# A change to a kernel

A Trainium2 kernel in raw Bass. Each change is traced through the code before it is run; then its result is given, and at the end why.

## The inputs

From the reference program:

~~~python
kernel_name = 'mk_vit_tower_d1_tok_img1024_r4_61b719'
~~~

The reference program's inputs, by name, type and shape:

~~~text
x: float32 [64, 3, 96, 96]
L0_tok_ln1_g: float32 [768]
L0_tok_ln1_b: float32 [768]
L0_tok_W_proj: float32 [768, 256]
L0_tok_b_proj: float32 [256]
L0_tok_ln2_g: float32 [256]
L0_tok_ln2_b: float32 [256]
L0_tok_cls_token: float32 [1, 1, 256]
L0_tok_pos_emb: float32 [1, 37, 256]
L0_attn_Wq: float32 [256, 256]
L0_attn_bq: float32 [256]
L0_attn_Wk: float32 [256, 256]
L0_attn_bk: float32 [256]
L0_attn_Wv: float32 [256, 256]
L0_attn_bv: float32 [256]
L0_attn_Wo: float32 [256, 256]
L0_attn_bo: float32 [256]
L0_ffn_rhs: float32 [256, 256]
~~~

## The kernel

This version passes the check below. Parts that the changes do not touch are left out, as marked.

~~~python
from contextlib import ExitStack
import concourse.bass as bass
from concourse import mybir
ALU = mybir.AluOpType
ACT = mybir.ActivationFunctionType
AX = mybir.AxisListType
F32 = mybir.dt.float32
BF16 = mybir.dt.bfloat16
I32 = mybir.dt.int32
P = 128
EPS = 1e-5
INT8_MAX = 127.0
AMAX_FLOOR = 1e-12
ROUND = 12582912.0
RSQRT_SEED = 0x5F3759DF
MASKED = -1e30
def vit_block(nc, x, ln1_g, ln1_b, W_proj, b_proj, ln2_g, ln2_b, cls_token, pos_emb,
              Wq, bq, Wk, bk, Wv, bv, Wo, bo, rhs, c_ident, c_decay, c_even, out):
    B, C, H, W = x.shape
    PS = 16
    NH_, NW = H // PS, W // PS
    NP = NH_ * NW
    T = NP + 1
    D = Wq.shape[0]
    PD = C * PS * PS
    HD = 16
    HEADS = D // HD
    KC = PD // P
    DC = D // P
    HPC = P // (2 * HD)
    HP = HEADS // 2
    VW = 2 * HD + 2
    G = 16
    NG = B // G
    SR = G * NH_
    STRIP = PS * W
    NT_ = G * NP
    TILES = -(-NT_ // P)
    CLS = NT_
    TOK = NT_ + 1
    ROWS = [min(P, TOK - P * t) for t in range(TILES)]
    PROWS = [min(P, NT_ - P * t) for t in range(TILES)]
    CROW = ROWS[-1] - 1
    IB = 2
    NB = G // IB
    JP = 64
    AR = 64 + NP
    SW = DC * 2
    HALF = NT_ // 2
    NX = 2 * KC
    NQK = 4 * DC
    O_BANK, RING, NRING = 4, 5, 3
    O_COL = 512 - HP * VW
    PARTS = ((0, 3), (3, TILES))
    ST = 3
    assert D == 256 and T <= JP and NP <= 64 and NG * G == B and CROW % 32 == 0
    with ExitStack() as ctx:
        def sb(name, shape, dt=F32):
            return ctx.enter_context(nc.sbuf_tensor(name, shape, dt))
        def sem(name):
            return ctx.enter_context(nc.semaphore(name))
        ps = ctx.enter_context(nc.psum_tensor("ps", [P, 8, 512], F32))
# ... lines 63 to 83 left out
        pos = sb("pos", [P, TILES, D])
# ... lines 85 to 91 left out
        xn = sb("xn", [SR, NW, KC, P])
# ... lines 93 to 96 left out
        hn = sb("hn", [P, TILES, D])
        hT = sb("hT", [P, DC, TOK])
        vs = sb("vs", [P, 2, TILES, HP, VW])
        V = sb("V", [P, G, HP, VW])
        Q = sb("Q", [P, DC, NT_])
        KK = sb("KK", [P, DC, G, 2, T])
# ... lines 103 to 108 left out
        after = raw4[:].rearrange("p i c d -> p (i c) d")
        h2 = after[:, 0:TILES, :]
        zq = after[:, TILES:2 * TILES, :]
        zb = sb("zb", [P, TILES, D], BF16)
        qT = sb("qT", [P, TILES, DC, P], BF16)
        fo = zq
        res = sb("res", [P, TILES, D])
        st1 = sb("st1", [P, NW, 2, 6])
        st2, st3, st4 = (sb(f"st{i}", [P, TILES, 2, 3]) for i in (2, 3, 4))
        mv1 = sb("mv1", [P, NW, 2])
        rn = {i: sb(f"rn{i}", [P, 2, NW]) for i in range(1, 5)}
        nw = sb("nw", [P, 3, NW])
        tick = sb("tick", [1, 1])
        tock = sb("tock", [1, 2])
        cm = sb("cm", [P, 2, TILES])
        lsc = sb("lsc", [P, 3, TILES])
        vscr = nc.dram_tensor("vscr", (2, TOK, HP * VW), F32, kind="Internal").ap()
        s_ident = sem("s_ident")
        s_wp = sem("s_wp")
        s_const = sem("s_const")
        s_wT = sem("s_wT")
# ... lines 130 to 132 left out
        s_wg = sem("s_wg")
        s_pos = sem("s_pos")
        s_setup_pool = sem("s_setup_pool")
        s_chain = sem("s_chain")
        s_x = sem("s_x")
        s_ln = [None] + [sem(f"s_ln{i}") for i in range(1, 5)]
        s_xn = sem("s_xn")
        s_xt = sem("s_xt")
        s_xe = sem("s_xe")
        s_xa = sem("s_xa")
        s_pj = sem("s_pj")
        s_y = sem("s_y")
        s_z = sem("s_z")
        s_m = sem("s_m")
        s_h = sem("s_h")
        s_hb = sem("s_hb")
        s_hn = sem("s_hn")
# ... lines 150 to 180 left out
        def out_pieces():
            for t in range(TILES):
                r = 0
                while r < PROWS[t]:
                    i, n = divmod(P * t + r, NP)
                    k = min(NP - n, PROWS[t] - r)
                    yield t, r, i, n, k
                    r += k
        PIECES = list(out_pieces())
        NOUT = len(PIECES) + 1
        def units(kind, *idx):
            return [(kind, i) for i in idx]
        T5 = range(TILES)
        GAPS = [(units("wo", *T5), units("st", 0, 1) + units("qk", 4), units("st", 2, 3) + units("qk", 5)),
                (units("ln1", 0) + units("qk", 6, 7) + units("xn", 0, 1, 2),
                 units("xt", 0, 1) + units("xn", 3) + units("xt", 2),
                 units("xn", 4) + units("xt", 3) + units("xn", 5) + units("xt", 4, 5)),
                (units("xt", 6, 7, 8, 9), units("xt", 10, 11) + units("ln4", 0), units("pj", 0)),
                (units("zq", *T5) + units("pj", 1), units("am", 0, 1), units("pj", 2) + units("am", 2, 3, 4)),
                (units("ln2", 0) + units("z", 0, 1, 2) + units("pj", 3), units("rd", 0), units("pj", 4)),
                (units("ln2", 1) + units("z", 3, 4) + units("qt", 0, 1) + units("ff", 0, 1, 2) + units("qt", 2)
                 + units("ff", 3, 4), units("ln3", 0) + units("hn", 0, 1, 2), []),
                (units("ht", 0, 1, 2) + units("vv", 0, 1), units("ln3", 1) + units("hn", 3, 4) + units("vv", 2),
                 units("qk", 0)),
                (units("qk", 1, 2) + units("ht", 3, 4), units("vv", 3), units("vv", 4) + units("qk", 3))]
        FRONT = [u for u in units("st", 0, 1, 2, 3) + units("ln1", 0) + units("xn", *range(NW)) + units("wg", 0)
                 + units("xt", *range(NX)) + units("pj", 0, 1, 2) + units("pos", 0) + units("ln2", 0)
                 + units("z", 0, 1, 2) + units("pj", 3, 4) + units("ln2", 1) + units("z", 3, 4)
                 + units("weights", 0) + units("ln3", 0) + units("hn", 0, 1, 2) + units("ht", 0, 1, 2)
                 + units("vv", 0, 1, 2) + units("ln3", 1) + units("hn", 3, 4) + units("qk", 0, 1, 2, 3)
                 + units("ht", 3, 4) + units("vv", 3, 4) + units("c0", 0)]
        BACK = units("wo", *T5) + units("ln4", 0) + units("zq", *T5) + units("am", *T5) + units("rd", 0) \
            + units("qt", 0, 1, 2) + units("ff", *T5)
        RING_KINDS = ("wo", "qk", "xt", "pj", "qt", "ff", "ht", "vv", "c0")
        BACK_KINDS = ("wo", "ln4", "zq", "am", "rd", "qt", "ff")
        assert len(GAPS) == NB and TILES == 5 and ST * 4 == 2 * NW
        def late(u):
            return u[0] == "qk" and u[1] >= NQK // 2
        def group_of(u, g):
            return g if late(u) else g - 1 if u[0] in BACK_KINDS else g + 1
        class Segment:
            def __init__(self, gaps, back, front, before):
                def runs(u):
                    return late(u) or (back if u[0] in BACK_KINDS else front)
                self.gaps = [[[u for u in part if runs(u)] for part in gap] for gap in gaps]
                order = [u for gap in self.gaps for part in gap for u in part if u[0] in RING_KINDS]
                ring = before.ring if before else []
                assert len(ring) >= NRING or not before
                self.bank, self.prev = {}, {}
                start = before.next_bank if before else 0
                prior = [(u, -1) for u in ring[-NRING:]]
                line = prior + [(u, 0) for u in order]
# ... lines 233 to 236 left out
        PROLOGUE = Segment([(FRONT, [])], False, True, None)
        FIRST = Segment(GAPS, False, True, PROLOGUE)
        SLOT = Segment(GAPS, True, True, FIRST)
        assert SLOT.next_bank == FIRST.next_bank and SLOT.ring[-NRING:] == FIRST.ring[-NRING:]
        LAST = Segment(GAPS, True, False, SLOT)
        EPILOGUE = Segment([(BACK, [])], True, False, LAST)
        def bcast_rows(vec, n):
            return vec.rearrange("(a d) -> a d", a=1).partition_broadcast(n).rearrange("p a d -> p (a d)")
        IDENT_LOADS = [(ident[:], c_ident), (decay[0:NP, :], c_decay), (even[:], c_even)]
        WP_LOADS = []
# ... lines 247 to 253 left out
        CONST_LOADS = [(g2[:], bcast_rows(ln2_g, P)), (b2[:], bcast_rows(ln2_b, P)), (ob[:], bcast_rows(bo, P)),
                       (h[CROW:CROW + 1, TILES - 1, :], cls_token[0, :, :]),
                       (hb[CROW:CROW + 1, TILES - 1, :], pos_emb[0, 0:1, :])]
        for t, r, i, k0, k in PIECES:
            CONST_LOADS.append((pos[r:r + k, t, :], pos_emb[0, 1 + k0:1 + k0 + k, :]))
        for i, w in enumerate((Wq, Wk, Wv, Wo, rhs)):
            CONST_LOADS.append((raw4[:, i, :, :], w.rearrange("(c p) d -> p c d", p=P)))
        for dst, b in ((bqc, bq), (bkc, bk), (bvc, bv)):
            CONST_LOADS.append((dst[:], b.rearrange("(c p) -> p c", p=P)))
        def after(eng, semaphore, count):
            if not isinstance(count, int) or count > 0:
                eng.wait_ge(semaphore, count)
        def slots(eng, slot):
            slot(0, FIRST)
            with eng.Fori(1, NG - 1) as g:
                slot(g, SLOT)
            slot(NG - 1, LAST)
        CHAIN = 163
        def pt_evac(eng, g, b, c):
            eng.wait_ge(s_pt, g * (NB * DC) + b * DC + c + 1)
            src = ps[:, c, :].rearrange("p (n r) -> p n r", n=HPC)[:, :, 0:AR]
            if c:
                ins = eng.activation(pT[:, c, :, :], src, ACT.Copy)
            else:
                ins = eng.tensor_copy(pT[:, c, :, :], src)
            ins.then_inc(s_pe[c], 1)
        def xt_evac(eng, f, i, bank):
            eng.wait_ge(s_xt, f * NX + i + 1)
            j, k = divmod(i, KC)
            dst = xT[:, k, :].rearrange("p (s j u) -> p j u s", j=2, u=3)[:, j]
            src = ps[:, bank, 0:3 * SR].rearrange("p (u s) -> p u s", u=3)
            if i % 2:
                eng.activation(dst, src, ACT.Copy).then_inc(s_xa, 1)
            else:
                eng.tensor_copy(dst, src).then_inc(s_xe, 1)
        @block.sync
        def _(sp):
            for dst, src in IDENT_LOADS:
                sp.dma_start(dst, src).then_inc(s_ident, 16)
            for dst, src in WP_LOADS:
                sp.dma_start(dst, src, allow_slow_non_contiguous=True).then_inc(s_wp, 16)
            for dst, src in CONST_LOADS:
                sp.dma_start(dst, src, allow_slow_non_contiguous=True).then_inc(s_const, 16)
            def values(f):
                after(sp, s_vld, f * 64)
                sp.wait_ge(s_ve, f * (2 * TILES) + 2 * TILES)
                full = P * (TILES - 1)
                for e in range(2):
                    sp.dma_start(vscr[e, 0:full, :].rearrange("(t p) n -> p t n", p=P),
                                 vs[:, e, 0:TILES - 1, :, :].rearrange("p t a b -> p t (a b)")).then_inc(s_vst, 16)
                    sp.dma_start(vscr[e, full:TOK, :],
                                 vs[0:ROWS[-1], e, TILES - 1, :, :].rearrange("p a b -> p (a b)")).then_inc(s_vst, 16)
            def results(g):
                for t in range(TILES):
                    sp.wait_ge(s_res, g * TILES + t + 2)
                    for tt, r, i, k0, k in PIECES:
                        if tt == t:
                            sp.dma_start(out[bass.ds(g * G + i, 1), 1 + k0:1 + k0 + k, :].rearrange("a n d -> (a n) d"),
                                         res[r:r + k, t, :]).then_inc(s_out, 16)
                sp.dma_start(out[bass.ds(g * G, G), 0:1, :].rearrange("i a d -> a i d"),
                             res[CROW:CROW + 1, TILES - 1, :].unsqueeze(1).to_broadcast([1, G, D])
                             ).then_inc(s_out, 16)
            def slot(g, seg):
                if seg is not FIRST:
                    results(g - 1)
                if seg is not LAST:
                    values(g + 1)
            values(0)
            slots(sp, slot)
            results(NG - 1)
            sp.wait_ge(s_out, NG * NOUT * 16 + 1)
        @block.gpsimd
        def _(pool):
            def load_x(f):
                after(pool, s_xn, f * NW)
                for c in range(C):
                    src = x[bass.ds(f * G, G), c].rearrange("b (h r) w -> b h (r w)", h=NH_)
                    pool.dma_start(xs[:, c, :], src).then_inc(s_x, 16)
            def tokens(f):
                for t in T5:
                    r = PROWS[t]
                    pool.wait_ge(s_z, f * TILES + t + 1)
                    pool.tensor_tensor(y[0:r, t, :], y[0:r, t, :], g2[0:r, :], ALU.mult).then_inc(s_m, 1)
                    pool.wait_ge(s_m, f * TILES + t + 1)
                    pool.tensor_tensor(h[0:r, t, :], y[0:r, t, :], pos[0:r, t, :], ALU.add).then_inc(s_h, 1)
            def residual(g):
                after(pool, s_h2, g * TILES)
                pool.wait_ge(s_h, g * TILES + TILES)
                for t in T5:
                    r = ROWS[t]
                    pool.tensor_tensor(hb[0:r, t, :], h[0:r, t, :], ob[0:r, :], ALU.add).then_inc(s_hb, 1)
            def results(g):
                for t in T5:
                    r = ROWS[t]
                    pool.wait_ge(s_fo, g * TILES + t + 1)
                    pool.wait_ge(s_out, g * (NOUT * 16) + 1)
                    pool.tensor_tensor(res[0:r, t, :], fo[0:r, t, :], h2[0:r, t, :], ALU.add).then_inc(s_res, 1)
            def slot(g, seg):
                if seg is not LAST:
                    load_x(g + 1)
                residual(g)
                if seg is not LAST:
                    tokens(g + 1)
                if seg is not FIRST:
                    results(g - 1)
            load_x(0)
            pool.memset(tock[:, 0:1], 0.0).then_inc(s_out, 1)
            pool.memset(V[:], 0.0).then_inc(s_setup_pool, 1)
            pool.memset(tock[:, 1:2], 0.0).then_inc(s_res, 1)
            pool.memset(vs[:], 0.0).then_inc(s_setup_pool, 1)
            pool.memset(pr_[:], 0.0).then_inc(s_setup_pool, 1)
            pool.wait_ge(s_setup_pool, 3)
            pool.memset(vs[:, 0, :, :, 2 * HD:2 * HD + 1], 1.0).then_inc(s_setup_pool, 1)
            pool.memset(vs[:, 1, :, :, 2 * HD + 1:VW], 1.0).then_inc(s_setup_pool, 1)
            pool.wait_ge(s_pos, 1)
            tokens(0)
            pool.wait_ge(s_ready, 1)
            slots(pool, slot)
            results(NG - 1)
        @block.scalar
        def _(act):
            def normalise(dst, src, n, r, t):
                return act.activation(dst[0:r, t, :], src[0:r, t, :], ACT.Identity, bias=rn[n][0:r, 1, t:t + 1],
                                      scale=rn[n][0:r, 0, t:t + 1])
            def part_ready(f, n, t):
                for p, (lo, _) in enumerate(PARTS):
                    if t == lo:
                        act.wait_ge(s_ln[n], f * len(PARTS) + p + 1)
            def unit(g, u, seg):
                kind, i = u
                bank, f = seg.bank.get(u), group_of(u, g)
                if kind == "xn":
                    if i == 0:
                        act.wait_ge(s_ln[1], f + 1)
                        after(act, s_xt, f * NX)
                    src = xs[:, :, :].rearrange("p c (r w q) -> p w c r q", w=NW, q=PS)[:, i]
                    act.activation(xn[:, i, :, :].rearrange("p (c h) (r q) -> p c (h r) q", c=C, q=PS), src,
                                   ACT.Identity, bias=rn[1][0:SR, 1, i:i + 1],
                                   scale=rn[1][0:SR, 0, i:i + 1]).then_inc(s_xn, 1)
                elif kind == "z":
                    part_ready(f, 2, i)
                    normalise(y, y, 2, PROWS[i], i).then_inc(s_z, 1)
                elif kind == "hn":
                    part_ready(f, 3, i)
                    if i == 0:
                        after(act, s_ht, f * TILES)
                    normalise(hn, h, 3, ROWS[i], i).then_inc(s_hn, 1)
                elif kind == "zq":
                    if i == 0:
                        act.wait_ge(s_ln[4], f + 1)
                    normalise(zq, h2, 4, ROWS[i], i).then_inc(s_zq, 1)
                elif kind == "xt" and i % 2:
                    xt_evac(act, f, i, bank)
                elif kind == "vv":
                    if i == 0:
                        after(act, s_vst, f * 64)
                    r = ROWS[i]
                    act.wait_ge(s_v, f * TILES + i + 1)
                    src = ps[0:r, bank, 0:D].rearrange("p (a e d) -> p a e d", e=2, d=HD)
                    for e in range(2):
                        act.activation(vs[0:r, e, i, :, e * HD:(e + 1) * HD], src[:, :, e, :],
                                       ACT.Copy).then_inc(s_ve, 1)
                elif kind == "qk" and i % 2:
                    j, c = divmod(i // 2, 2)
                    act.wait_ge(s_qk, f * NQK + i + 1)
                    for e in range(2):
                        act.activation(KK[:, c, j * G // 2:(j + 1) * G // 2, e, 1:T],
                                       ps[:, bank, 0:HALF].rearrange("p (i n) -> p i n", n=NP), ACT.Identity,
                                       bias=bkm[:, e, c:c + 1], scale=even[:, e:e + 1]).then_inc(s_ke, 1)
                elif kind == "c0":
                    act.wait_ge(s_c0, 1)
                    act.activation(oT[:, :, CLS], ps[:, bank, 0:DC], ACT.Copy).then_inc(s_c0e, 1)
                    for c in range(DC):
                        for e in range(2):
                            act.activation(KK[:, c, :, e, 0], ps[:, bank, DC + c:DC + c + 1].to_broadcast([P, G]),
                                           ACT.Identity, bias=bkm[:, e, c:c + 1],
                                           scale=even[:, e:e + 1]).then_inc(s_c0e, 1)
                elif kind == "qt":
                    tiles = range(2 * i, min(2 * i + 2, TILES))
                    r = ROWS[tiles[-1]]
                    act.wait_ge(s_qt, f * 3 + i + 1)
                    src = ps[:, bank, 0:2 * P].bitcast(BF16).rearrange("p (t c n) -> p t c n", t=2, c=DC)
                    act.activation(qT[:, tiles[0]:tiles[-1] + 1, :, 0:r], src[:, 0:len(tiles), :, 0:r],
                                   ACT.Copy).then_inc(s_qte, 1)
            def load_values(g):
                after(act, s_pv, g * NB)
                act.wait_ge(s_vst, g * 64 + 64)
                for e in range(2):
                    act.dma_start(V[64 * e + 1:64 * e + 1 + NP, :, :, :].rearrange("p i a b -> p i (a b)"),
                                  vscr[e, 0:NT_, :].rearrange("(i p) n -> p i n", p=NP)).then_inc(s_vld, 16)
                    act.dma_start(V[64 * e:64 * e + 1, :, :, :].rearrange("p i a b -> p i (a b)"),
                                  vscr[e, CLS:TOK, :].unsqueeze(1).to_broadcast([1, G, HP * VW])
                                  ).then_inc(s_vld, 16)
            def slot(g, seg):
                load_values(g)
                for b in range(NB):
                    act.wait_ge(s_sub, g * NB + b + 1)
                    act.activation(pr_[0:AR, :, 0:T], pr_[0:AR, :, 0:T], ACT.Exp).then_inc(s_exp, 1)
                    for u in seg.gaps[b][0]:
                        unit(g, u, seg)
                    pt_evac(act, g, b, 1)
                    for u in seg.gaps[b][1] + seg.gaps[b][2]:
                        unit(g, u, seg)
# ... lines 457 to 464 left out
        def _(pe):
            def drained(u, group):
                kind, i = u
                if kind == "xt":
                    pe.wait_ge(s_xa if i % 2 else s_xe, group * KC + i // 2 + 1)
                elif kind == "pj":
                    pe.wait_ge(s_y, group * TILES + i + 1)
# ... lines 472 to 487 left out
            def unit(g, u, seg):
# ... lines 489 to 495 left out
                if kind == "xt":
                    j, k = divmod(i, KC)
                    if k == 0:
                        pe.wait_ge(s_xn, f * NW + 3 * (j + 1))
                    for w in range(3):
                        mm = pe.transpose(ps[:, bank, w * SR:(w + 1) * SR], xn[:, 3 * j + w, k, :], ident[0:SR, 0:SR])
# ... lines 502 to 590 left out
            def prob_transposes(g, b):
                pe.wait_ge(s_exp, g * NB + b + 1)
                for c in range(DC):
                    for s in range(HPC):
                        n = s * SW + c * 2
                        mm = pe.transpose(ps[:, c, s * P:s * P + AR],
                                          pr_[0:AR, n:n + 2, :].rearrange("p e n -> p (e n)"), ident[0:AR, 0:AR])
                    mm.then_inc(s_pt, 1)
# ... lines 599 to 612 left out
            def out_transposes(g, b):
                pe.wait_ge(s_on, g * NB + b + 1)
                for c in range(DC):
                    mm = pe.transpose(ps[:, O_BANK, c * P:c * P + AR], on[0:AR, c * P:(c + 1) * P],
                                      ident[0:AR, 0:AR])
                mm.then_inc(s_ot, 1)
            def slot(g, seg):
                for b in range(NB):
                    scores(g, b)
                    if b > 0:
                        out_transposes(g, b - 1)
                    elif seg is not FIRST:
                        out_transposes(g - 1, NB - 1)
                    for u in seg.gaps[b][0]:
                        unit(g, u, seg)
                    prob_transposes(g, b)
                    for u in seg.gaps[b][1]:
                        unit(g, u, seg)
                    attend(g, b)
                    for u in seg.gaps[b][2]:
                        unit(g, u, seg)
# ... lines 634 to 664 left out
            pe.wait_ge(s_c0e, 1 + 2 * DC)
            slots(pe, slot)
            out_transposes(NG - 1, NB - 1)
            for u in BACK:
                unit(NG, u, EPILOGUE)
        @block.vector
        def _(dve):
            done, base = [0], [0]
            def mark(ins):
                done[0] += 1
                ins.then_inc(s_chain, 1)
            def settle():
                dve.wait_ge(s_chain, base[0] + done[0])
            def step(ins):
                mark(ins)
                settle()
            def rsqrt(mean, out, lo, hi, r, final):
                v, t, o = nw[0:r, 0, lo:hi], nw[0:r, 1, lo:hi], nw[0:r, 2, lo:hi]
                settle()
                step(dve.tensor_scalar(t.bitcast(I32), v.bitcast(I32), 1, None, ALU.logical_shift_right))
                step(dve.tensor_scalar(o.bitcast(I32), t.bitcast(I32), -1.0, float(RSQRT_SEED), ALU.mult, ALU.add))
                for i in range(3):
                    step(dve.tensor_tensor(t, o, o, ALU.mult))
                    step(dve.scalar_tensor_tensor(t, t, -0.5, v, ALU.mult, ALU.mult))
                    step(dve.scalar_tensor_tensor(out[0:r, 0, lo:hi] if i == 2 else o, t, 1.5, o,
                                                  ALU.add, ALU.mult))
                dve.scalar_tensor_tensor(out[0:r, 1, lo:hi], mean, -1.0, out[0:r, 0, lo:hi],
                                         ALU.mult, ALU.mult).then_inc(final, 1)
            def token_norm(st, out, lo, hi, final):
                mean, diff, v = cm[:, 0, lo:hi], cm[:, 1, lo:hi], nw[:, 0, lo:hi]
                settle()
                mark(dve.tensor_tensor(diff, st[:, lo:hi, 0, 1], st[:, lo:hi, 1, 1], ALU.subtract))
                mark(dve.tensor_tensor(v, st[:, lo:hi, 0, 2], st[:, lo:hi, 1, 2], ALU.add))
                mark(dve.tensor_tensor(mean, st[:, lo:hi, 0, 1], st[:, lo:hi, 1, 1], ALU.add))
                settle()
                mark(dve.scalar_tensor_tensor(diff, diff, 0.25, diff, ALU.mult, ALU.mult))
                mark(dve.tensor_scalar(v, v, 1.0 / D, EPS, ALU.mult, ALU.add))
                mark(dve.tensor_scalar(mean, mean, 0.5, None, ALU.mult))
                settle()
                mark(dve.tensor_tensor(v, v, diff, ALU.add))
                rsqrt(mean, out, lo, hi, P, final)
            def stats(st, t, r, src):
                mark(dve.bn_stats(st[0:r, t, :, :].rearrange("p a b -> p (a b)"), src))
            def unit(g, u, seg):
                kind, i = u
                bank, f = seg.bank.get(u), group_of(u, g)
                if kind == "st":
                    if i == 0:
                        dve.wait_ge(s_x, f * (16 * C) + 16 * C)
                    for n in range(i * ST, (i + 1) * ST):
                        w, hf = divmod(n, 2)
                        src = xs[:, :, :].rearrange("p c (h r w q) -> p w h c r q", h=2, w=NW, q=PS)[:, w, hf]
                        mark(dve.bn_stats(st1[0:SR, w, hf, :], src))
                elif kind == "ln1":
                    settle()
                    dve.tensor_copy(tick[:], st1[0:1, 0, 0, 0:1])
                    for w in range(NW):
                        mark(dve.bn_aggr(mv1[0:SR, w, :], st1[0:SR, w, :, :]))
                    settle()
                    mark(dve.tensor_scalar(nw[0:SR, 0, :], mv1[0:SR, :, 1], EPS, None, ALU.add))
                    rsqrt(mv1[0:SR, :, 0], rn[1], 0, NW, SR, s_ln[1])
                elif kind == "ln2":
                    token_norm(st2, rn[2], *PARTS[i], s_ln[2])
                elif kind == "ln3":
                    for t in range(*PARTS[i]):
                        dve.wait_ge(s_h, f * TILES + t + 1)
                        stats(st3, t, ROWS[t], h[0:ROWS[t], t, :])
                    token_norm(st3, rn[3], *PARTS[i], s_ln[3])
                elif kind == "ln4":
                    token_norm(st4, rn[4], 0, TILES, s_ln[4])
                elif kind == "am":
                    r = ROWS[i]
                    dve.wait_ge(s_zq, f * TILES + i + 1)
                    mark(dve.tensor_reduce(lsc[0:r, 0, i:i + 1], zq[0:r, i, :], AX.X, ALU.max,
                                           apply_absolute_value=True))
                elif kind == "rd":
                    settle()
                    step(dve.tensor_scalar(lsc[:, 1, :], lsc[:, 0, :], AMAX_FLOOR, 1.0 / INT8_MAX,
                                           ALU.max, ALU.mult))
                    step(dve.reciprocal(lsc[:, 2, :], lsc[:, 1, :]))
                    for t in T5:
                        r = ROWS[t]
                        mark(dve.tensor_scalar(zq[0:r, t, :], zq[0:r, t, :], lsc[0:r, 2, t:t + 1], ROUND,
                                               ALU.mult, ALU.add))
                    settle()
                    for t in T5:
                        r = ROWS[t]
                        dve.tensor_scalar(zb[0:r, t, :], zq[0:r, t, :], ROUND, None, ALU.subtract).then_inc(s_zb, 1)
                elif kind == "xt" and i % 2 == 0:
                    xt_evac(dve, f, i, bank)
                elif kind == "pj":
                    r = PROWS[i]
                    dve.wait_ge(s_pj, f * TILES + i + 1)
                    dve.tensor_tensor(y[0:r, i, :], ps[0:r, bank, 0:D], yb[0:r, :], ALU.add).then_inc(s_y, 1)
                    dve.wait_ge(s_y, f * TILES + i + 1)
                    stats(st2, i, r, y[0:r, i, :])
                elif kind == "ht":
                    r = ROWS[i]
                    dve.wait_ge(s_ht, f * TILES + i + 1)
                    dve.tensor_copy(hT[:, :, P * i:P * i + r],
                                    ps[:, bank, 0:DC * P].rearrange("p (c n) -> p c n", c=DC)[:, :, 0:r]
                                    ).then_inc(s_he, 1)
                elif kind == "qk" and i % 2 == 0:
                    j, c = divmod(i // 2, 2)
                    dve.wait_ge(s_qk, f * NQK + i + 1)
                    dve.tensor_scalar(Q[:, c, j * HALF:(j + 1) * HALF], ps[:, bank, 0:HALF], bqc[:, c:c + 1],
                                      float(HD) ** -0.5, ALU.add, ALU.mult).then_inc(s_qe, 1)
                elif kind == "wo":
                    r = ROWS[i]
                    dve.wait_ge(s_wo, f * TILES + i + 1)
                    dve.wait_ge(s_hb, f * TILES + i + 1)
                    dve.wait_ge(s_res, f * TILES + 1)
                    dve.tensor_tensor(h2[0:r, i, :], ps[0:r, bank, 0:D], hb[0:r, i, :], ALU.add).then_inc(s_h2, 1)
                    dve.wait_ge(s_h2, f * TILES + i + 1)
                    stats(st4, i, r, h2[0:r, i, :])
                elif kind == "ff":
                    r = ROWS[i]
                    dve.wait_ge(s_ff, f * TILES + i + 1)
                    dve.scalar_tensor_tensor(fo[0:r, i, :], ps[0:r, bank, 0:D], lsc[0:r, 1, i:i + 1], rsb[0:r, :],
                                             ALU.mult, ALU.mult).then_inc(s_fo, 1)
            def softmax(g, b):
                dve.wait_ge(s_s, g * NB + b + 1)
                S = ps[0:AR, 0:HPC, 0:SW * T].rearrange("p s (m n) -> p s m n", n=T)
                rowmax = mx[0:AR, :].rearrange("p (s m) -> p s m", s=HPC)
                step(dve.tensor_reduce(rowmax, S, AX.X, ALU.max))
                dve.tensor_tensor(pr_[0:AR, :, 0:T].rearrange("p (s m) n -> p s m n", s=HPC), S,
                                  rowmax.unsqueeze(3).to_broadcast([AR, HPC, SW, T]), ALU.subtract).then_inc(s_sub, 1)
            def norm(g, b):
                dve.wait_ge(s_pv, g * NB + b + 1)
                O = ps[0:AR, O_BANK, O_COL:O_COL + HP * VW].rearrange("p (a v) -> p a v", v=VW)
                step(dve.reciprocal(den[0:AR, :].rearrange("p (a e) -> p a e", e=2), O[:, :, 2 * HD:VW]))
                dve.tensor_tensor(on[0:AR, :].rearrange("p (a e d) -> p a e d", e=2, d=HD),
                                  O[:, :, 0:2 * HD].rearrange("p a (e d) -> p a e d", e=2),
                                  den[0:AR, :].rearrange("p (a e) -> p a e", e=2).unsqueeze(3)
                                  .to_broadcast([AR, HP, 2, HD]), ALU.mult).then_inc(s_on, 1)
            def ot_evac(g, b):
                dve.wait_ge(s_ot, g * NB + b + 1)
                i = b * IB
                dve.tensor_copy(oT[:, :, i * NP:(i + 2) * NP].rearrange("p c (a n) -> p c a n", a=2),
                                ps[:, O_BANK, 0:DC * P].rearrange("p (c a n) -> p c a n", c=DC, a=2)[:, :, :, 0:NP]
                                ).then_inc(s_oe, 1)
            def slot(g, seg):
                for b in range(NB):
                    softmax(g, b)
                    if b > 0:
                        ot_evac(g, b - 1)
                    elif seg is not FIRST:
                        ot_evac(g - 1, NB - 1)
                    for u in seg.gaps[b][0]:
                        unit(g, u, seg)
                    pt_evac(dve, g, b, 0)
                    for u in seg.gaps[b][1]:
                        unit(g, u, seg)
                    norm(g, b)
                    for u in seg.gaps[b][2]:
                        unit(g, u, seg)
            def setup_projection():
                dve.wait_ge(s_wp, 16 * len(WP_LOADS))
                for k in range(KC):
                    mark(dve.tensor_scalar(wg[:, k, :], wraw[:, k, :], g1[:, k:k + 1], None, ALU.mult))
                settle()
                dve.wait_ge(s_setup_pe, 1)
                dve.tensor_tensor(yb[:], ps[:, O_BANK, 0:D], yb[:], ALU.add).then_inc(s_wg, 1)
                dve.wait_ge(s_wg, 1)
            def setup_tokens():
                dve.wait_ge(s_const, 16 * len(CONST_LOADS))
                for t in T5:
                    r = PROWS[t]
                    mark(dve.tensor_tensor(pos[0:r, t, :], pos[0:r, t, :], b2[0:r, :], ALU.add))
                c1 = slice(CROW, CROW + 1)
                mark(dve.tensor_tensor(h[c1, TILES - 1, :], h[c1, TILES - 1, :], hb[c1, TILES - 1, :], ALU.add))
                settle()
                dve.tensor_copy(identb[:], ident[:]).then_inc(s_pos, 1)
            def setup_weights():
# ... lines 839 to 848 left out
                step(dve.tensor_reduce(rsc[:, 0, :], rT[:], AX.X, ALU.max, apply_absolute_value=True))
                step(dve.tensor_scalar(rsc[:, 1, :], rsc[:, 0, :], AMAX_FLOOR, 1.0 / INT8_MAX, ALU.max, ALU.mult))
                step(dve.reciprocal(rsc[:, 2, :], rsc[:, 1, :]))
                for m in range(DC):
                    mark(dve.tensor_scalar(rT[:, m, :], rT[:, m, :], rsc[:, 2, m:m + 1], ROUND, ALU.mult, ALU.add))
                    mark(dve.tensor_scalar(dg[:, m, :], ident[:], rsc[:, 1, m:m + 1], None, ALU.mult))
                settle()
                dve.tensor_scalar(rqT[:], rT[:], ROUND, None, ALU.subtract).then_inc(s_rq, 1)
                dve.wait_ge(s_setup_pe, 7)
                mark(dve.tensor_tensor(ob[:], ps[:, 0, 0:D], ob[:], ALU.add))
                dve.wait_ge(s_setup_pe, 8)
                mark(dve.tensor_copy(rq[:].rearrange("p k d -> p (k d)"), ps[:, 1, 0:D].bitcast(BF16)))
                dve.wait_ge(s_setup_pe, 9)
                mark(dve.tensor_copy(rsb[:], ps[:, 2, 0:D]))
                settle()
                dve.memset(ps[:, O_BANK, :], 1.0).then_inc(s_ready, 1)
            for m in (lsc, st2, st3, st4):
                mark(dve.memset(m[:], 1.0))
            mark(dve.memset(ones[:], 1.0))
            mark(dve.memset(rep[:], 0.0))
            for u in FRONT:
                if u[0] == "wg":
                    setup_projection()
                elif u[0] == "pos":
                    setup_tokens()
                elif u[0] == "weights":
                    setup_weights()
                unit(-1, u, PROLOGUE)
            slot(0, FIRST)
            before = done[0]
            with dve.Fori(1, NG - 1) as g:
                base[0] = (g - 1) * CHAIN
                slot(g, SLOT)
                assert done[0] - before == CHAIN, done[0] - before
# ... lines 883 to 887 left out
_INS = ['x', 'L0_tok_ln1_g', 'L0_tok_ln1_b', 'L0_tok_W_proj', 'L0_tok_b_proj', 'L0_tok_ln2_g', 'L0_tok_ln2_b',
        'L0_tok_cls_token', 'L0_tok_pos_emb', 'L0_attn_Wq', 'L0_attn_bq', 'L0_attn_Wk', 'L0_attn_bk', 'L0_attn_Wv',
        'L0_attn_bv', 'L0_attn_Wo', 'L0_attn_bo', 'L0_ffn_rhs']
_OUT = ((64, 37, 256), 'float32')
def constants():
    import numpy as np
    i, j = np.arange(1, 37)[:, None], np.arange(37)[None, :]
    head = np.arange(128) // 16
    return {"c_ident": np.eye(128, dtype=np.float32),
            "c_decay": np.where(j > i, MASKED, j - i).astype(np.float32),
            "c_even": np.stack([head % 2 == 0, head % 2 == 1], axis=1).astype(np.float32)}
def kernel(**inputs):
# ... lines 900 to 904 left out
    for name, value in [(n, inputs[n]) for n in _INS] + list(constants().items()):
        a = np.ascontiguousarray(value)
        arrays[f"in_{name}"] = a
        args.append(nc.dram_tensor(f"in_{name}", a.shape, mybir.dt.from_np(a.dtype), kind="ExternalInput").ap())
    args.append(nc.dram_tensor("out_0", _OUT[0], F32, kind="ExternalOutput").ap())
# ... lines 910 to 913 left out
~~~

## The check

Each version is built for the chip and then run in the instruction-level simulator with its race detector on. The run must end, and the outputs must be finite and agree with the reference within bounds. A version can fail by a data race, a semaphore race, a deadlock, NaN or inf, wrong values, a read of memory that it has not written, or a refusal by the build. The simulator fills memory that was never written with NaN and refuses most reads of bytes that still belong to an earlier tile.

## Change 1, to the kernel above

~~~diff
--- before.py
+++ after.py
@@ -12,7 +12,7 @@
 INT8_MAX = 127.0
 AMAX_FLOOR = 1e-12
 ROUND = 12582912.0
-RSQRT_SEED = 0x5F3759DF
+RSQRT_SEED = 0x5F3759DF + (1 << 23)
 MASKED = -1e30
 def vit_block(nc, x, ln1_g, ln1_b, W_proj, b_proj, ln2_g, ln2_b, cls_token, pos_emb,
               Wq, bq, Wk, bk, Wv, bv, Wo, bo, rhs, c_ident, c_decay, c_even, out):
@@ -114,13 +114,14 @@
         fo = zq
         res = sb("res", [P, TILES, D])
         st1 = sb("st1", [P, NW, 2, 6])
-        st2, st3, st4 = (sb(f"st{i}", [P, TILES, 2, 3]) for i in (2, 3, 4))
+        st_ = {i: sb(f"st{i}", [P, TILES, 2, 3]) for i in (2, 3, 4)}
         mv1 = sb("mv1", [P, NW, 2])
         rn = {i: sb(f"rn{i}", [P, 2, NW]) for i in range(1, 5)}
-        nw = sb("nw", [P, 3, NW])
+        nw = sb("nw", [P, 5, NW])
         tick = sb("tick", [1, 1])
         tock = sb("tock", [1, 2])
-        cm = sb("cm", [P, 2, TILES])
+        cst = sb("cst", [P, 3, NW])
+        cm = sb("cm", [P, TILES])
         lsc = sb("lsc", [P, 3, TILES])
         vscr = nc.dram_tensor("vscr", (2, TOK, HP * VW), F32, kind="Internal").ap()
         s_ident = sem("s_ident")
@@ -136,6 +137,9 @@
         s_chain = sem("s_chain")
         s_x = sem("s_x")
         s_ln = [None] + [sem(f"s_ln{i}") for i in range(1, 5)]
+        s_mv = sem("s_mv")
+        s_st = [None, None] + [sem(f"s_st{i}") for i in range(2, 5)]
+        s_pool = sem("s_pool")
         s_xn = sem("s_xn")
         s_xt = sem("s_xt")
         s_xe = sem("s_xe")
@@ -191,28 +195,31 @@
         def units(kind, *idx):
             return [(kind, i) for i in idx]
         T5 = range(TILES)
-        GAPS = [(units("wo", *T5), units("st", 0, 1) + units("qk", 4), units("st", 2, 3) + units("qk", 5)),
-                (units("ln1", 0) + units("qk", 6, 7) + units("xn", 0, 1, 2),
-                 units("xt", 0, 1) + units("xn", 3) + units("xt", 2),
-                 units("xn", 4) + units("xt", 3) + units("xn", 5) + units("xt", 4, 5)),
-                (units("xt", 6, 7, 8, 9), units("xt", 10, 11) + units("ln4", 0), units("pj", 0)),
-                (units("zq", *T5) + units("pj", 1), units("am", 0, 1), units("pj", 2) + units("am", 2, 3, 4)),
-                (units("ln2", 0) + units("z", 0, 1, 2) + units("pj", 3), units("rd", 0), units("pj", 4)),
-                (units("ln2", 1) + units("z", 3, 4) + units("qt", 0, 1) + units("ff", 0, 1, 2) + units("qt", 2)
-                 + units("ff", 3, 4), units("ln3", 0) + units("hn", 0, 1, 2), []),
-                (units("ht", 0, 1, 2) + units("vv", 0, 1), units("ln3", 1) + units("hn", 3, 4) + units("vv", 2),
-                 units("qk", 0)),
-                (units("qk", 1, 2) + units("ht", 3, 4), units("vv", 3), units("vv", 4) + units("qk", 3))]
+        GAPS = [(units("qk", 4) + units("wo", 0, 1) + units("st", 0) + units("wo", 2, 3, 4), units("st", 1),
+                 units("qk", 5) + units("st", 2)),
+                (units("st", 3) + units("ln1", 0) + units("qk", 6, 7) + units("xn", 0), units("xn", 1, 2),
+                 units("xt", 0, 1) + units("xn", 3) + units("xt", 2, 3)),
+                (units("xn", 4) + units("xt", 4, 5) + units("xn", 5), units("xt", 6, 7),
+                 units("xt", 8, 9, 10, 11)),
+                (units("zq", 0, 1) + units("pj", 0), units("am", 0, 1) + units("zq", 2, 3, 4),
+                 units("pj", 1) + units("am", 2, 3, 4)),
+                (units("pj", 2), units("rd", 0), units("pj", 3)),
+                (units("z", 0, 1, 2) + units("qt", 0, 1) + units("ff", 0, 1) + units("pj", 4), units("qt", 2),
+                 units("ff", 2, 3, 4)),
+                (units("hs", 0, 1, 2) + units("z", 3, 4) + units("hn", 0, 1, 2) + units("ht", 0, 1, 2)
+                 + units("vv", 0), [], units("vv", 1, 2) + units("hs", 3, 4)),
+                (units("qk", 0, 1) + units("hn", 3, 4) + units("ht", 3, 4), units("vv", 3),
+                 units("qk", 2, 3) + units("vv", 4))]
         FRONT = [u for u in units("st", 0, 1, 2, 3) + units("ln1", 0) + units("xn", *range(NW)) + units("wg", 0)
-                 + units("xt", *range(NX)) + units("pj", 0, 1, 2) + units("pos", 0) + units("ln2", 0)
-                 + units("z", 0, 1, 2) + units("pj", 3, 4) + units("ln2", 1) + units("z", 3, 4)
-                 + units("weights", 0) + units("ln3", 0) + units("hn", 0, 1, 2) + units("ht", 0, 1, 2)
-                 + units("vv", 0, 1, 2) + units("ln3", 1) + units("hn", 3, 4) + units("qk", 0, 1, 2, 3)
+                 + units("xt", *range(NX)) + units("pj", 0, 1, 2) + units("pos", 0)
+                 + units("z", 0, 1, 2) + units("pj", 3, 4) + units("z", 3, 4)
+                 + units("weights", 0) + units("hs", 0, 1, 2) + units("hn", 0, 1, 2) + units("ht", 0, 1, 2)
+                 + units("vv", 0, 1, 2) + units("hs", 3, 4) + units("hn", 3, 4) + units("qk", 0, 1, 2, 3)
                  + units("ht", 3, 4) + units("vv", 3, 4) + units("c0", 0)]
-        BACK = units("wo", *T5) + units("ln4", 0) + units("zq", *T5) + units("am", *T5) + units("rd", 0) \
+        BACK = units("wo", *T5) + units("zq", *T5) + units("am", *T5) + units("rd", 0) \
             + units("qt", 0, 1, 2) + units("ff", *T5)
         RING_KINDS = ("wo", "qk", "xt", "pj", "qt", "ff", "ht", "vv", "c0")
-        BACK_KINDS = ("wo", "ln4", "zq", "am", "rd", "qt", "ff")
+        BACK_KINDS = ("wo", "zq", "am", "rd", "qt", "ff")
         assert len(GAPS) == NB and TILES == 5 and ST * 4 == 2 * NW
         def late(u):
             return u[0] == "qk" and u[1] >= NQK // 2
@@ -268,7 +275,8 @@
             with eng.Fori(1, NG - 1) as g:
                 slot(g, SLOT)
             slot(NG - 1, LAST)
-        CHAIN = 163
+        POOL_CHAIN = 121
+        CHAIN = 40
         def pt_evac(eng, g, b, c):
             eng.wait_ge(s_pt, g * (NB * DC) + b * DC + c + 1)
             src = ps[:, c, :].rearrange("p (n r) -> p n r", n=HPC)[:, :, 0:AR]
@@ -324,13 +332,53 @@
             sp.wait_ge(s_out, NG * NOUT * 16 + 1)
         @block.gpsimd
         def _(pool):
+            done, base = [0], [0]
+            def mark(ins):
+                done[0] += 1
+                ins.then_inc(s_pool, 1)
+            def settle():
+                pool.wait_ge(s_pool, base[0] + done[0])
+            def step(ins):
+                mark(ins)
+                settle()
+            def rsqrt(out, lo, hi, r, final):
+                v4, minus_mean, t, o, half = (nw[0:r, k, lo:hi] for k in range(5))
+                eighth, three_halves = cst[0:r, 0, lo:hi], cst[0:r, 1, lo:hi]
+                settle()
+                mark(pool.tensor_tensor(half, v4, eighth, ALU.mult))
+                step(pool.tensor_scalar(o.bitcast(I32), v4.bitcast(I32), -0.5, float(RSQRT_SEED), ALU.mult, ALU.add))
+                for i in range(3):
+                    step(pool.tensor_tensor(t, o, o, ALU.mult))
+                    step(pool.tensor_tensor(t, t, half, ALU.mult))
+                    step(pool.tensor_tensor(t, t, three_halves, ALU.add))
+                    step(pool.tensor_tensor(out[0:r, 0, lo:hi] if i == 2 else o, t, o, ALU.mult))
+                pool.tensor_tensor(out[0:r, 1, lo:hi], minus_mean, out[0:r, 0, lo:hi], ALU.mult).then_inc(final, 1)
+            def token_norm(f, n, lo, hi):
+                st, diff = st_[n], cm[:, lo:hi]
+                v4, minus_mean = nw[:, 0, lo:hi], nw[:, 1, lo:hi]
+                pool.wait_ge(s_st[n], f * TILES + hi)
+                mark(pool.tensor_tensor(diff, st[:, lo:hi, 0, 1], st[:, lo:hi, 1, 1], ALU.subtract))
+                mark(pool.tensor_tensor(v4, st[:, lo:hi, 0, 2], st[:, lo:hi, 1, 2], ALU.add))
+                mark(pool.tensor_tensor(minus_mean, st[:, lo:hi, 0, 1], st[:, lo:hi, 1, 1], ALU.add))
+                settle()
+                mark(pool.tensor_tensor(diff, diff, diff, ALU.mult))
+                mark(pool.tensor_scalar(v4, v4, 4.0 / D, 4.0 * EPS, ALU.mult, ALU.add))
+                mark(pool.tensor_scalar(minus_mean, minus_mean, -0.5, None, ALU.mult))
+                settle()
+                mark(pool.tensor_tensor(v4, v4, diff, ALU.add))
+                rsqrt(rn[n], lo, hi, P, s_ln[n])
+            def patch_norm(f):
+                pool.wait_ge(s_mv, f + 1)
+                mark(pool.tensor_tensor(nw[0:SR, 1, :], mv1[0:SR, :, 0], cst[0:SR, 2, :], ALU.mult))
+                mark(pool.tensor_scalar(nw[0:SR, 0, :], mv1[0:SR, :, 1], 4.0, 4.0 * EPS, ALU.mult, ALU.add))
+                rsqrt(rn[1], 0, NW, SR, s_ln[1])
             def load_x(f):
                 after(pool, s_xn, f * NW)
                 for c in range(C):
                     src = x[bass.ds(f * G, G), c].rearrange("b (h r) w -> b h (r w)", h=NH_)
                     pool.dma_start(xs[:, c, :], src).then_inc(s_x, 16)
-            def tokens(f):
-                for t in T5:
+            def tokens(f, lo, hi):
+                for t in range(lo, hi):
                     r = PROWS[t]
                     pool.wait_ge(s_z, f * TILES + t + 1)
                     pool.tensor_tensor(y[0:r, t, :], y[0:r, t, :], g2[0:r, :], ALU.mult).then_inc(s_m, 1)
@@ -348,16 +396,30 @@
                     pool.wait_ge(s_fo, g * TILES + t + 1)
                     pool.wait_ge(s_out, g * (NOUT * 16) + 1)
                     pool.tensor_tensor(res[0:r, t, :], fo[0:r, t, :], h2[0:r, t, :], ALU.add).then_inc(s_res, 1)
+            def front(f):
+                token_norm(f, 2, *PARTS[0])
+                tokens(f, *PARTS[0])
+                token_norm(f, 2, *PARTS[1])
+                token_norm(f, 3, *PARTS[0])
+                tokens(f, *PARTS[1])
+                token_norm(f, 3, *PARTS[1])
             def slot(g, seg):
                 if seg is not LAST:
                     load_x(g + 1)
                 residual(g)
                 if seg is not LAST:
-                    tokens(g + 1)
+                    patch_norm(g + 1)
+                if seg is not FIRST:
+                    token_norm(g - 1, 4, 0, TILES)
+                if seg is not LAST:
+                    front(g + 1)
                 if seg is not FIRST:
                     results(g - 1)
             load_x(0)
             pool.memset(tock[:, 0:1], 0.0).then_inc(s_out, 1)
+            for k, value in enumerate((-0.125, 1.5, -1.0)):
+                mark(pool.memset(cst[:, k, :], value))
+            settle()
             pool.memset(V[:], 0.0).then_inc(s_setup_pool, 1)
             pool.memset(tock[:, 1:2], 0.0).then_inc(s_res, 1)
             pool.memset(vs[:], 0.0).then_inc(s_setup_pool, 1)
@@ -365,10 +427,19 @@
             pool.wait_ge(s_setup_pool, 3)
             pool.memset(vs[:, 0, :, :, 2 * HD:2 * HD + 1], 1.0).then_inc(s_setup_pool, 1)
             pool.memset(vs[:, 1, :, :, 2 * HD + 1:VW], 1.0).then_inc(s_setup_pool, 1)
+            patch_norm(0)
             pool.wait_ge(s_pos, 1)
-            tokens(0)
+            front(0)
             pool.wait_ge(s_ready, 1)
-            slots(pool, slot)
+            slot(0, FIRST)
+            before = done[0]
+            with pool.Fori(1, NG - 1) as g:
+                base[0] = (g - 1) * POOL_CHAIN
+                slot(g, SLOT)
+                assert done[0] - before == POOL_CHAIN, done[0] - before
+            base[0] = (NG - 3) * POOL_CHAIN
+            slot(NG - 1, LAST)
+            token_norm(NG - 1, 4, 0, TILES)
             results(NG - 1)
         @block.scalar
         def _(act):
@@ -678,33 +749,8 @@
             def step(ins):
                 mark(ins)
                 settle()
-            def rsqrt(mean, out, lo, hi, r, final):
-                v, t, o = nw[0:r, 0, lo:hi], nw[0:r, 1, lo:hi], nw[0:r, 2, lo:hi]
-                settle()
-                step(dve.tensor_scalar(t.bitcast(I32), v.bitcast(I32), 1, None, ALU.logical_shift_right))
-                step(dve.tensor_scalar(o.bitcast(I32), t.bitcast(I32), -1.0, float(RSQRT_SEED), ALU.mult, ALU.add))
-                for i in range(3):
-                    step(dve.tensor_tensor(t, o, o, ALU.mult))
-                    step(dve.scalar_tensor_tensor(t, t, -0.5, v, ALU.mult, ALU.mult))
-                    step(dve.scalar_tensor_tensor(out[0:r, 0, lo:hi] if i == 2 else o, t, 1.5, o,
-                                                  ALU.add, ALU.mult))
-                dve.scalar_tensor_tensor(out[0:r, 1, lo:hi], mean, -1.0, out[0:r, 0, lo:hi],
-                                         ALU.mult, ALU.mult).then_inc(final, 1)
-            def token_norm(st, out, lo, hi, final):
-                mean, diff, v = cm[:, 0, lo:hi], cm[:, 1, lo:hi], nw[:, 0, lo:hi]
-                settle()
-                mark(dve.tensor_tensor(diff, st[:, lo:hi, 0, 1], st[:, lo:hi, 1, 1], ALU.subtract))
-                mark(dve.tensor_tensor(v, st[:, lo:hi, 0, 2], st[:, lo:hi, 1, 2], ALU.add))
-                mark(dve.tensor_tensor(mean, st[:, lo:hi, 0, 1], st[:, lo:hi, 1, 1], ALU.add))
-                settle()
-                mark(dve.scalar_tensor_tensor(diff, diff, 0.25, diff, ALU.mult, ALU.mult))
-                mark(dve.tensor_scalar(v, v, 1.0 / D, EPS, ALU.mult, ALU.add))
-                mark(dve.tensor_scalar(mean, mean, 0.5, None, ALU.mult))
-                settle()
-                mark(dve.tensor_tensor(v, v, diff, ALU.add))
-                rsqrt(mean, out, lo, hi, P, final)
-            def stats(st, t, r, src):
-                mark(dve.bn_stats(st[0:r, t, :, :].rearrange("p a b -> p (a b)"), src))
+            def stats(n, t, r, src):
+                dve.bn_stats(st_[n][0:r, t, :, :].rearrange("p a b -> p (a b)"), src).then_inc(s_st[n], 1)
             def unit(g, u, seg):
                 kind, i = u
                 bank, f = seg.bank.get(u), group_of(u, g)
@@ -719,19 +765,11 @@
                     settle()
                     dve.tensor_copy(tick[:], st1[0:1, 0, 0, 0:1])
                     for w in range(NW):
-                        mark(dve.bn_aggr(mv1[0:SR, w, :], st1[0:SR, w, :, :]))
-                    settle()
-                    mark(dve.tensor_scalar(nw[0:SR, 0, :], mv1[0:SR, :, 1], EPS, None, ALU.add))
-                    rsqrt(mv1[0:SR, :, 0], rn[1], 0, NW, SR, s_ln[1])
-                elif kind == "ln2":
-                    token_norm(st2, rn[2], *PARTS[i], s_ln[2])
-                elif kind == "ln3":
-                    for t in range(*PARTS[i]):
-                        dve.wait_ge(s_h, f * TILES + t + 1)
-                        stats(st3, t, ROWS[t], h[0:ROWS[t], t, :])
-                    token_norm(st3, rn[3], *PARTS[i], s_ln[3])
-                elif kind == "ln4":
-                    token_norm(st4, rn[4], 0, TILES, s_ln[4])
+                        ins = dve.bn_aggr(mv1[0:SR, w, :], st1[0:SR, w, :, :])
+                    ins.then_inc(s_mv, 1)
+                elif kind == "hs":
+                    dve.wait_ge(s_h, f * TILES + i + 1)
+                    stats(3, i, ROWS[i], h[0:ROWS[i], i, :])
                 elif kind == "am":
                     r = ROWS[i]
                     dve.wait_ge(s_zq, f * TILES + i + 1)
@@ -757,7 +795,7 @@
                     dve.wait_ge(s_pj, f * TILES + i + 1)
                     dve.tensor_tensor(y[0:r, i, :], ps[0:r, bank, 0:D], yb[0:r, :], ALU.add).then_inc(s_y, 1)
                     dve.wait_ge(s_y, f * TILES + i + 1)
-                    stats(st2, i, r, y[0:r, i, :])
+                    stats(2, i, r, y[0:r, i, :])
                 elif kind == "ht":
                     r = ROWS[i]
                     dve.wait_ge(s_ht, f * TILES + i + 1)
@@ -776,7 +814,7 @@
                     dve.wait_ge(s_res, f * TILES + 1)
                     dve.tensor_tensor(h2[0:r, i, :], ps[0:r, bank, 0:D], hb[0:r, i, :], ALU.add).then_inc(s_h2, 1)
                     dve.wait_ge(s_h2, f * TILES + i + 1)
-                    stats(st4, i, r, h2[0:r, i, :])
+                    stats(4, i, r, h2[0:r, i, :])
                 elif kind == "ff":
                     r = ROWS[i]
                     dve.wait_ge(s_ff, f * TILES + i + 1)
@@ -862,7 +900,7 @@
                 mark(dve.tensor_copy(rsb[:], ps[:, 2, 0:D]))
                 settle()
                 dve.memset(ps[:, O_BANK, :], 1.0).then_inc(s_ready, 1)
-            for m in (lsc, st2, st3, st4):
+            for m in (lsc, st_[2], st_[3], st_[4]):
                 mark(dve.memset(m[:], 1.0))
             mark(dve.memset(ones[:], 1.0))
             mark(dve.memset(rep[:], 0.0))
~~~

### Trace

1. The hunks in order.
- `RSQRT_SEED` gains `1 << 23`.
- `st2..st4` become the dict `st_`; `nw` grows to 5 planes, `cst` [P,3,NW] is new, `cm` loses a plane.
- New semaphores: `s_mv`, `s_st[2..4]`, `s_pool`.
- `GAPS`, `FRONT`, `BACK` and `BACK_KINDS` are reordered; `ln2`/`ln4` units go and `hs` replaces `ln3`.
- `POOL_CHAIN = 121`, `CHAIN = 40`.
- Pool gains `rsqrt`, `token_norm`, `patch_norm`, `front`, the `cst` memsets and its own Fori.
- DVE loses the norms, keeps bn_stats/bn_aggr, and signals `s_st`/`s_mv`.

2. Arithmetic. `v4` is 4(var+eps): sums times `4.0 / D`, plus `4.0 * EPS`, plus diff squared, where the old form had 0.25·diff². The seed word is `bits(v4) * -0.5 + 0x5FB759DF`. Adding 1<<23 doubles the float, giving 2/sqrt(v4) = 1/sqrt(v). `half` = v4·(-0.125) = -0.5v, so `t = o*o*half + 1.5` and `o = t*o` is Newton, three times. Could the lost shift and fp32 rounding hurt? The integer rounds by tens to about a hundred units, far under the seed's own error. `minus_mean` is -0.5·(sum of half means), or `mv1 * -1`; the bias is its product with the scale. Values hold.

3. Constants and rows. `cst` planes hold -0.125, 1.5, -1.0, settled on `s_pool` before use. `token_norm` reads all 128 partitions of `st_`, but the last tile's stats cover 65 rows (64 for `st_[2]`). `for m in (lsc, st_[2], st_[3], st_[4])` memsets the rest to 1.0 on DVE, whose marks are settled at `ln1` before any bn_stats on those buffers. Every `nw` plane is written before it is read: `half` and `o` in `rsqrt`, then a settle. All operands are SBUF, so Pool may take them.

4. Chain counts. Pool per SLOT: `rsqrt` marks 1+1+12 = 14; `patch_norm` 2+14 = 16; `token_norm` 7+14 = 21; five of them give 105; total 121, as asserted. DVE per SLOT: st 12, am 5, rd 2+5, softmax 8, norm 8 = 40. NG = 4, so the Fori runs g = 1, 2; bases are 0 and 121. Afterwards `base[0] = (NG - 3) * POOL_CHAIN` = 121 supplies the untraced second trip. Only Pool increments `s_pool`, and each `s_st[n]` has DVE alone, so no foreign increment can satisfy a wait.

5. Does the single `ins.then_inc(s_mv, 1)` cover six bn_aggr writes? The Trainium skill's PSUM page calls the VectorE queue strict FIFO, and the increment belongs to the last engine instruction, so the earlier five precede it on that pipe. Their inputs were settled before `tick`. Overwriting `mv1` for the next group needs new `x`, whose `load_x` waits `s_xn`, which follows `s_ln[1]`, the end of `patch_norm`.

6. Reuse of `st_` across engines. `st_[2]` for f+1 needs `x` of f+1, and Pool issues that load only after `front(f)` has settled its reads. `st_[3]` for f+1 is behind `s_h` of f+1, later on Pool. `st_[4]` for f+1 is behind `dve.wait_ge(s_res, f * TILES + 1)` in `wo`: for group 1 that is 6 = 1 + 5, meaning `results(0)`, which follows `token_norm(0, 4, ...)`. All three are closed.

7. Reuse of `rn`. `rn[2]`: `tokens(f)` waits `s_z` before Pool reaches f+1. `rn[3]`: part 1 of `hn` feeds `ht`, which DVE drains before the next slot. `rn[4]`: `am` waits `s_zq` before DVE can reach the next `wo`. `z` rewrites `y` in place while bn_stats reads it? `s_ln[2]` follows `s_st[2]`, which that bn_stats increments.

8. Pool against itself: can a final multiply still be reading `nw` plane 1 when the next norm writes it? It increments `s_ln`, not `s_pool`.
- `token_norm(2)` part 0 (columns 0:3) to part 1 (3:5): disjoint, and `tokens` waits `s_z` between.
- `token_norm(2)` part 1 to `token_norm(3)` part 0: disjoint.
- `token_norm(4)` to `token_norm(2)`: `pj` 2 follows `am`, which waits `s_zq`.
- `patch_norm` to `token_norm(g-1, 4)`: overlap on 0:5, with no semaphore path, since `wo` stats precede `ln1` on DVE.

9. That last pair is a write after a read on the same partitions of one engine. The GPSIMD page has each core finish its share of instruction N before starting N+1; its hazard is partitions that another core handled, absent here. Two other instructions also stand between. Pool already had this shape: `residual(g)` reads `h` and `tokens(g + 1)` rewrites it, with `s_hb` for g first awaited in the next slot. Read-after-write pairs inside the norms are all settled.

10. Unit lists. `GAPS` still has xt 0–11, qk 0–7, st 0–3, xn 0–5, and five each of wo, zq, am, pj, z, ff, hs, hn, ht, vv. Ring units total 35+13 = 48, a multiple of 3; both FIRST and SLOT end qk 2, qk 3, vv 4, consistent with the segment assert. The bank assignment itself is partly left out.

11. Readiness. xt 0 follows xn 0–2; xt 6 follows xn 3–5. qk 4–7 finish by gap 1, before block 4 needs them. qk 0–3 use tokens 0:288, tiles 0–2, filled in gap 6. ff 0, 1 follow qt 0; ff 4 follows qt 2.

12. Cycle hunt, middle trip g = 1. Pool issues `load_x(2)` before anything that waits on this slot, so `st` 0 between `wo` 1 and 2 is fed. `residual(1)` waits `s_h2 >= 5` from `wo` of group 0, whose `s_hb` and `s_res` are already there. `patch_norm(2)` needs `ln1` in gap 1; ACT waits at xn 0. `token_norm(0, 4)` releases zq in gap 3. Part 0 of norm 2 needs pj 2 (gap 4), z 0–2 come in gap 5, pj 4 ends DVE's first part of gap 5, and part 1 follows. hs 0–2 open gap 6 with `s_h` available; `token_norm(3)` part 0 precedes `tokens` part 1, so hn 0–2 do not wait on hs 3. z 3, 4 precede hn on ACT; hs 3, 4 close gap 6; hn 3, 4 come in gap 7. No cycle.

13. Ends. Prologue: `patch_norm(0)` needs only st/ln1; DVE reaches `pos` after pj 2 with nothing from Pool but `load_x(0)` and `patch_norm(0)`, which precede Pool's wait on `s_pos`. LAST: `residual(3)`, `token_norm(2, 4)`, `results(2)`. Then `token_norm(3, 4)` waits `s_st[4] >= 20` from the epilogue's `wo`, which needs `s_res >= 16` = 1+15, met. The printed lines leave out the ACT and DVE tails, which run `BACK`.

14. SBUF growth is about a hundred bytes per partition. PE's `drained` and `unit` are partly left out and unchanged.

15. Weighing: counts, values, reuse and ordering all close. The riskiest new access is Pool's rewrite of `nw` plane 1 after `patch_norm`, closed by same-core order and the existing `h` pattern of `residual`/`tokens`. The forecast is that the version passes, with leftover risk in the hidden ring and drain lines.

Verdict before the run: it passes the check (chance of passing: 84 in 100).

### Result

The version failed with a data race.

~~~text
RaceCondition: Single-core race (core 0)
WRITE(nw) without proper synchronization with prior op READ(nw) which is Pool instruction #281, but this WRITE is only synchronized with Pool instructions through #280.
Prior Instruction I-920 :  PL TensorTensor wait:S[s_pool]>=R[Pool_tmp_917] out=[dt.float32@rn1_set+6:[[12, 96], [1, 6]]] in=[dt.float32@nw_set+6:[[30, 96], [1, 6]], dt.float32@rn1_set:[[12, 96], [1, 6]]] op=AluOpType.mult  update:S[s_ln1]++1
Current Instruction I-928 :  PL TensorTensor out=[dt.float32@nw_set+6:[[30, 128], [1, 5]]] in=[dt.float32@st4_set+1:[[30, 128], [6, 5]], dt.float32@st4_set+4:[[30, 128], [6, 5]]] op=AluOpType.add  update:S[s_pool]++1
~~~

## Trying a fix

Steps 8 and 9 found this pair and excused it: I-920, Pool #281, reads `nw` plane 1 and signals only `s_ln1`; I-928 of `token_norm(g - 1, 4, ...)` rewrites it, synchronised through #280. `tokens` at least waits `s_m` before rewriting `h`. Pool must await `s_ln[1]`.

~~~diff
--- before.py
+++ after.py
@@ -373,4 +373,5 @@
                 mark(pool.tensor_scalar(nw[0:SR, 0, :], mv1[0:SR, :, 1], 4.0, 4.0 * EPS, ALU.mult, ALU.add))
                 rsqrt(rn[1], 0, NW, SR, s_ln[1])
+                pool.wait_ge(s_ln[1], f + 1)
             def load_x(f):
                 after(pool, s_xn, f * NW)
~~~

`patch_norm(f)` raises `s_ln[1]` exactly once, to `f + 1`, and only Pool raises it, so the wait covers the last multiply and cannot block on another engine. `POOL_CHAIN` stays 121. The other norm hand-overs pass through `s_z`, `s_zq` or the `ht` units on DVE. What remains is a fault later in the run that this race hid, most likely in the unprinted ring and drain lines under the reordered units. Chance of passing: 84 in 100.

The patched version passed the check.

The run confirms that `pool.wait_ge(s_ln[1], f + 1)` closes the reported pair and that no other fault stops the check; the patched version was not run on a chip. The wait cures the race. It gives up the overlap of the patch norm's last multiply with the next norm's first instructions, and it also stands in the prologue and FIRST, where norm 4 does not follow. No printed place shows the same slip.

## Why change 1 failed

The deciding rule is the race detector's: a Pool write needs a completion wait or an explicit drain that covers an earlier Pool read of the same bytes. Before the change the patch norm's last instruction took its mean from `mv1[0:SR, :, 0]`, while `ln4` wrote its mean into `cm`, so the two norms shared no bytes there.

On a chip (not run), both operands start at partition 0, so the same Q7 core handles the same partitions. The Trainium skill's GPSIMD page has a core finish its share before starting the next instruction, so likely only the checker objects.

The trace in hindsight. Step 8 found the exact pair: "overlap on 0:5, with no semaphore path". Step 9 then dismissed it because each core finishes its share of one instruction before the next, which step 15 calls "same-core order". That describes the cores; the check is a race detector that wanted a semaphore wait.

Step 9's support, "Pool already had this shape", is false. Before `tokens` rewrites `h`, it runs `pool.wait_ge(s_m, f * TILES + t + 1)` on a Pool multiply issued after `residual(g)`, so that wait also covers the reads of `h`. The change left no such wait between the two norms: the "two other instructions" are marked but not awaited before the write. Comparing the two stretches of code would have shown this, and step 15 repeats the false precedent. The patched version supplies the missing wait.

To carry over. When scratch shared by successive Pool routines is last read by an instruction that signals another semaphore than the chain's, check that before the next write to that scratch there is an explicit Pool drain or some wait that depends on that signal or on a later Pool compute completion. Before citing an older pattern as precedent, look for the wait that protects it.
